# A change to a kernel

A Trainium2 kernel in raw Bass. Each change is traced through the code before it is run; then its result is given, and at the end why.

## The inputs

From the reference program:

~~~python
kernel_name = 'mk_macaron_d1_jaxref_r8_c07d61'
~~~

The reference program's inputs, by name, type and shape:

~~~text
L0_attn_resid: float32 [4, 1024, 128]
L0_attn_norm_w: float32 [128]
L0_attn_skip_w: float32 [256, 128]
L0_attn_in_w: float32 [256, 128]
L0_attn_conv_w: float32 [256, 4]
L0_attn_conv_b: float32 [256]
L0_attn_wd1: float32 [64, 256]
L0_attn_wd2: float32 [256, 64]
L0_attn_wd2_b: float32 [256]
L0_attn_wb: float32 [16, 256]
L0_attn_wc: float32 [16, 256]
L0_attn_A_log: float32 [256, 16]
L0_attn_W_D: float32 [256]
L0_attn_out_w: float32 [128, 256]
L0_ffn_centroids: float32 [8, 128]
L0_ffn_gamma: float32 [8, 128]
L0_ffn_beta: float32 [8, 128]
L0_ffn_W1: float32 [8, 512, 128]
L0_ffn_b1: float32 [8, 512]
L0_ffn_W2: float32 [8, 128, 512]
L0_ffn_b2: float32 [8, 128]
~~~

## The kernel

This version passes the check below. Parts that the changes do not touch are left out, as marked.

~~~python
from contextlib import ExitStack
import concourse.bass as bass
from concourse import mybir
ALU = mybir.AluOpType
ACT = mybir.ActivationFunctionType
F32 = mybir.dt.float32
BF16 = mybir.dt.bfloat16
I32 = mybir.dt.int32
AX = mybir.AxisListType.X
P = 128
D = 128
E = 8
F = 512
FC = F // P
TOK = 4096
NT = TOK // P
ST = NT + E - 1
GT = 3
NG = ST // GT
XR = 4
YR = 4
PK = F + FC * D + FC + 2 + D
O_W2, O_B1 = F, F + FC * D
O_G, O_B, O_B2 = O_B1 + FC, O_B1 + FC + 1, O_B1 + FC + 2
EPS = 1e-5
H2 = 2
NS = 16
R = 64
TAPS = 4
C = 512
CT = C // P
NCH = TOK // C
HIST = 4
LOOPS = (NCH - 4) // 2
assert ST % GT == 0 and NT % 4 == 0
def lin(i, k, c):
    if isinstance(i, tuple):
        reg, a, b = i
        return reg * (a * k) + (b * k + c)
    return k * i + c
def wait(eng, sem, value):
    if not isinstance(value, int) or value > 0:
        eng.wait_ge(sem, value)
def at(i, size, off=0, n=None):
    n = size if n is None else n
    v = lin(i, size, off)
    return slice(v, v + n) if isinstance(v, int) else bass.ds(v, n)
def build(nc, a, out):
    with ExitStack() as ctx:
        def sb(name, shape, dt=F32):
            return ctx.enter_context(nc.sbuf_tensor(name, shape, dt))
        def ps(name, shape):
            return ctx.enter_context(nc.psum_tensor(name, shape, F32))
        def sem(name):
            return ctx.enter_context(nc.semaphore(name))
        X = sb("X", [P, NT, D])
        wall = sb("wall", [P, E, PK])
        centT = sb("centT", [D, E])
        DA, HB, HC = 4 * H2 * C, 4 * H2 * C, 4 * H2 * C
        XHN, WCN, YSN, XSN = NT * D, 3 * PK, YR * GT * D, XR * GT * D
        region = sb("region", [P, max(DA + HB + HC, XHN + WCN + YSN + XSN)])
        xh = region[:, 0:XHN].rearrange("p (t d) -> p t d", d=D)
        wcur = region[:, XHN:XHN + WCN].rearrange("p (r w) -> p r w", w=PK)
        ys = region[:, XHN + WCN:XHN + WCN + YSN].rearrange("p (t d) -> p t d", d=D)
        dA = region[:, 0:DA].rearrange("p (r h c) -> p r h c", r=4, h=H2)
        hb = region[:, DA:DA + HB].rearrange("p (r h c) -> p r h c", r=4, h=H2)
        hc = region[:, DA + HB:DA + HB + HC].rearrange("p (r h c) -> p r h c", r=4, h=H2)
        o = XHN + WCN + YSN
        xs = region[:, o:o + XSN].rearrange("p (t d) -> p t d", d=D)
        gath = xs
        xsT = sb("xsT", [D, 3, P])
        stat = sb("stat", [P, NT, 6])
        mom = sb("mom", [P, 4, NT])
# ... lines 74 to 88 left out
        eal = sb("eal", [P, NT])
        half_alpha = sb("half_alpha", [P, NT])
        slot_f = sb("slot_f", [P, NT])
        slot = sb("slot", [P, NT], I32)
        small = sb("small", [P, 8, E])
        nti = sb("nti", [P, 2, E], I32)
        cmp = sb("cmp", [P, ST, E])
        texf = sb("texf", [P, ST])
        tex = sb("tex", [P, ST], I32)
        ident = sb("ident", [P, P])
        upper = sb("upper", [P, P], BF16)
        ones_b = sb("ones_b", [P, P], BF16)
        ones_f = sb("ones_f", [P, NT * E])
        desc = sb("desc", [P, E])
        jcon = sb("jcon", [P, ST])
        rowsel = sb("rowsel", [P, 32])
        sel = sb("sel", [P, 32, P], BF16)
        par = sb("par", [P, 2 * NS + 7])
        alog = par[:, 0:2 * NS]
# ... lines 108 to 119 left out
        xr = sb("xr", [P, CT, D])
        xrT = sb("xrT", [D, 2, HIST + C])
        cst = sb("cst", [P, CT, 6])
        cmom = sb("cmom", [P, 4, CT])
        csm = sb("csm", [P, 11, CT])
# ... lines 125 to 135 left out
        ftT = yg
        hT = bu[:, :, :, :].rearrange("p r h c -> p (r h c)")[:, 0:3 * FC * P].rearrange(
            "p (r c t) -> p r c t", r=3, c=FC)
        carry = sb("carry", [P, NS, H2])
        bank = [ps(f"bank{i}", [P, 512]) for i in range(8)]
        tr_ps = [bank[0], bank[1]]
        sc_ps = bank[2][:, 0:NT * E].rearrange("p (t e) -> p t e", e=E)
        rank_ps, tot_ps = bank[3][:, 0:NT * E], bank[3][:, NT * E:2 * NT * E]
        xt_ps = [bank[4][:, 0:P], bank[3][:, 0:P]]
        ha_ps = [bank[5], bank[7]]
        hd_ps = [bank[6], bank[2]]
        y_ps = [bank[0][:, 0:D], bank[1][:, 0:D]]
        w_ps = [bank[0], bank[1]]
        b_ps = [bank[2], bank[3]]
        c_ps = [bank[4], bank[5]]
        acc_ps = [bank[6], bank[7]]
        rows_d = nc.dram_tensor("sorted_rows", [ST * P, D], F32, kind="Internal").ap()
        res_d = nc.dram_tensor("sorted_results", [ST * P, D], F32, kind="Internal").ap()
        rows_v = rows_d.rearrange("(t p) d -> p t d", p=P)
        res_v = res_d.rearrange("(t p) d -> p t d", p=P)
        x_v = a["x"].rearrange("(t p) d -> p t d", p=P)
        out_v = out.rearrange("(t p) d -> p t d", p=P)
        s_x = [sem(f"x_loaded{i}") for i in range(NT // 4)]
        s_par = sem("params_loaded")
        s_w = sem("expert_weights_loaded")
        s_cent = sem("centroids_loaded")
        s_zero = sem("xs_zeroed")
        s_zst = sem("rows_zeroed")
        s_pc = sem("pool_consts")
        s_dc = sem("dve_consts")
        s_ea = sem("exp_a_log")
# ... lines 167 to 170 left out
        s_xh = sem("normed_ready")
# ... lines 172 to 175 left out
        s_ez = sem("alpha_exp_done")
        s_oh = sem("onehot_ready")
        s_rank = sem("ranks_done")
        s_slot = sem("slots_ready")
        s_tex = sem("tile_experts_ready")
        s_scat = sem("rows_scattered")
        s_xs = [sem(f"sorted_loaded{i}") for i in range(NG)]
        s_xt = sem("sorted_transposed")
        s_xsT = sem("sortedT_copied")
        s_wc = sem("weights_current")
        s_h = sem("hidden_done")
        s_ra = sem("relu_act_done")
        s_rd = sem("relu_dve_done")
        s_y = sem("result_done")
        s_ys = sem("result_copied")
        s_yst = sem("results_stored")
        s_g = [sem(f"gathered{i}") for i in range(XR * GT)]
        s_x1 = sem("ffn_residual_added")
        s_out = sem("output_stored")
        s_cln = sem("m_variances_ready")
        s_cl = sem("m_logs_ready")
        s_cr = sem("m_rstd_ready")
        s_nb = sem("m_scale_bias_ready")
        s_xr = sem("m_normed_ready")
        s_u0 = sem("m_transposed")
# ... lines 201 to 234 left out
        def _(sp):
            for g in range(NT // 4):
                sp.dma_start(X[:, 4 * g:4 * g + 4, :], x_v[:, 4 * g:4 * g + 4, :]).then_inc(s_x[g], 16)
            sp.dma_start(centT[:, :], a["centT"]).then_inc(s_cent, 16)
            sp.dma_start(wall[:, :, 0:O_B2], a["experts"]).then_inc(s_w, 16)
            sp.dma_start(wall[:, :, O_B2:PK], a["b2"].partition_broadcast(P)).then_inc(s_w, 16)
            sp.wait_ge(s_zero, 1)
            for t in range(0, ST, XR * GT):
                n = min(XR * GT, ST - t)
                sp.dma_start(rows_v[:, t:t + n, :], xs[:, 0:n, :]).then_inc(s_zst, 16)
            for dst, src in ((par, "par"), (in_wT, "in_wT"), (skip_wT, "skip_wT"), (wd2T, "wd2T")):
                sp.dma_start(dst[:, :], a[src]).then_inc(s_par, 16)
            for dst, src in ((wrbcT, "wrbcT"), (out_wT, "out_wT")):
                sp.dma_start(dst[:, :, :], a[src]).then_inc(s_par, 16)
            sp.dma_start(cw[:, :, :], a["conv_wT"].partition_broadcast(P)).then_inc(s_par, 16)
            for f in range(2):
                sp.wait_ge(s_scat, 16 * NT * (f + 1))
                def load(g):
                    if g >= XR:
                        sp.wait_ge(s_xt, ST * f + GT * (g - XR + 1))
                    r = g % XR
                    sp.dma_start(xs[:, GT * r:GT * r + GT, :],
                                 rows_v[:, GT * g:GT * g + GT, :]).then_inc(s_xs[g], 16)
                for g in range(XR):
                    load(g)
                for g in range(NG):
                    sp.wait_ge(s_ys, ST * f + GT * (g + 1))
                    r = g % YR
                    sp.dma_start(res_v[:, GT * g:GT * g + GT, :],
                                 ys[:, GT * r:GT * r + GT, :]).then_inc(s_yst, 16)
                    if g + XR < NG:
                        load(g + XR)
            for g in range(NT // 4):
                sp.wait_ge(s_x1, NT + 4 * (g + 1))
                sp.dma_start(out_v[:, 4 * g:4 * g + 4, :], X[:, 4 * g:4 * g + 4, :]).then_inc(s_out, 16)
            sp.wait_ge(s_out, 16 * NT // 4)
        @block.gpsimd
        def _(pool):
            pool.memset(ident[:, :], 0.0).then_inc(s_pc, 1)
            pool.memset(upper[:, :], 0.0).then_inc(s_pc, 1)
            pool.memset(ones_b[:, :], 1.0).then_inc(s_pc, 1)
            pool.memset(ones_f[:, :], 1.0).then_inc(s_pc, 1)
            pool.memset(xrT[:, 0, 0:HIST], 0.0).then_inc(s_pc, 1)
            pool.wait_ge(s_pc, 5)
            pool.affine_select(out=ident[:, :], in_=ident[:, :], compare_op=ALU.not_equal, fill=1.0,
                               base=0, pattern=[[-1, P]], channel_multiplier=1).then_inc(s_pc, 1)
            pool.affine_select(out=upper[:, :], in_=upper[:, :], compare_op=ALU.is_ge, fill=1.0,
                               base=0, pattern=[[-1, P]], channel_multiplier=1).then_inc(s_pc, 1)
            pool.iota(desc[:, :], pattern=[[-1, E]], base=E, channel_multiplier=0,
                      allow_small_or_imprecise_dtypes=True).then_inc(s_pc, 1)
            pool.iota(jcon[:, :], pattern=[[1, ST]], base=0, channel_multiplier=0,
                      allow_small_or_imprecise_dtypes=True).then_inc(s_pc, 1)
            def scatter(f):
                pool.wait_ge(s_slot, f + 1)
                if f == 0:
                    pool.wait_ge(s_zst, 16 * -(-ST // (XR * GT)))
                pool.wait_ge(s_xh, NT * (f + 1))
                for t in range(NT):
                    pool.indirect_dma_start(rows_d, bass.IndirectOffsetOnAxis(ap=slot[:, t:t + 1], axis=0),
                                            xh[:, t, :], None).then_inc(s_scat, 16)
            def gather(f):
                pool.wait_ge(s_yst, 16 * NG * (f + 1))
                for t in range(NT):
                    r = t % (XR * GT)
                    if t >= XR * GT:
                        pool.wait_ge(s_x1, NT * f + t - XR * GT + 1)
                    pool.indirect_dma_start(gath[:, r, :], None, res_d,
                                            bass.IndirectOffsetOnAxis(ap=slot[:, t:t + 1], axis=0)
                                            ).then_inc(s_g[r], 16)
            def dtx(p, par_):
                wait(pool, s_dt, lin(p, 2, 2))
                wait(pool, s_xc, lin(p, 2, 2))
                pool.tensor_tensor(u[:, par_], dt[:, par_], xc[:, par_], ALU.mult).then_inc(s_u, 1)
            def gate(o, par_):
                wait(pool, s_yg, lin(o, 2, 2))
                wait(pool, s_sg, lin(o, 2, 2))
                pool.tensor_tensor(yg[:, :, :], yg[:, :, :], sg[:, par_], ALU.mult).then_inc(s_gate, 1)
            def window(g, par_, post, prep):
                for n in range(NS):
                    wait(pool, s_scan, lin(g, 2 * NS, 2 * n + 2))
                    wait(pool, s_cs, lin(g, NS, n + 1))
                    wait(pool, s_acc, lin(g, 2 * NS, 2 * (n - 4) + 2))
                    pool.tensor_tensor(hc[:, n % 4], hb[:, n % 4],
                                       cs[:, n % 4].unsqueeze(1).broadcast_to([P, H2, C]),
                                       ALU.mult).then_inc(s_hc, 1)
                    if n == 3 and post is not None:
                        gate(post, 1 - par_)
                    if n == 13 and prep is not None:
                        dtx(prep, 1 - par_)
            scatter(0)
            gather(0)
            dtx(0, 0)
            window(0, 0, None, 1)
            with pool.Fori(0, LOOPS) as i:
                window((i, 2, 1), 1, (i, 2, 0), (i, 2, 2))
                window((i, 2, 2), 0, (i, 2, 1), (i, 2, 3))
            for g in range(2 * LOOPS + 1, NCH):
                window(g, g % 2, g - 1, g + 1 if g + 1 < NCH else None)
            gate(NCH - 1, 1)
            scatter(1)
            gather(1)
        @block.scalar
        def _(act):
            nc.scalar.preload_act_table_set("natural_log_exp_and_others")
            def ffn(f):
                act.wait_ge(s_lnin, f + 1)
                nc.scalar.activation(lnl[:, :, :], lnin[:, :, :], ACT.Ln).then_inc(s_lnl, 1)
                act.wait_ge(s_lnl, f + 1)
                nc.scalar.activation(rst[:, :, :], lnl[:, :, :], ACT.Exp, scale=-0.5).then_inc(s_rst, 1)
                for g in range(NT // 4):
                    act.wait_ge(s_trA, NT // 4 * f + g + 1)
                    if g >= 2:
                        act.wait_ge(s_sc, NT // 4 * f + g - 1)
                    nc.scalar.activation(ftT[:, g % 2], tr_ps[g % 2][:, :], ACT.Copy).then_inc(s_ftT, 1)
                if f == 0:
                    act.wait_ge(s_par, 16 * 7)
                    nc.scalar.activation(expA[:, :], alog, ACT.Exp).then_inc(s_ea, 1)
                act.wait_ge(s_z, f + 1)
                nc.scalar.activation(eal[:, :], zal[:, :], ACT.Exp, scale=-1.0).then_inc(s_ez, 1)
                def tile(j, s):
                    wait(act, s_xt, lin(j, 1, ST * f + 1))
                    wait(act, s_wc, lin(j, 1, ST * f + 1))
                    wait(act, s_h, lin(j, 1, ST * f - 2))
                    nc.scalar.activation(xsT[:, s % GT], xt_ps[s % 2], ACT.Identity,
                                         scale=wcur[:, s % GT, O_G:O_G + 1],
                                         bias=wcur[:, s % GT, O_B:O_B + 1]).then_inc(s_xsT, 1)
                def relu(j, s):
                    wait(act, s_h, lin(j, 1, ST * f + 1))
                    wait(act, s_y, lin(j, 1, ST * f - 2))
                    for c in (0, 1):
                        nc.scalar.activation(hT[:, s % GT, c], ha_ps[s % 2][:, P * c:P * c + P], ACT.Relu,
                                             bias=wcur[:, s % GT, O_B1 + c:O_B1 + c + 1]).then_inc(s_ra, 1)
                U = 2 * GT
                tile(0, 0)
                for j in range(U):
                    tile(j + 1, j + 1)
                    relu(j, j)
                with act.Fori(1, ST // U) as i:
                    for s in range(U):
                        tile((i, U, s + 1), s + 1)
                        relu((i, U, s), s)
                for j in range(ST // U * U, ST):
                    if j + 1 < ST:
                        tile(j + 1, j + 1)
                    relu(j, j)
            def prep_norm(p):
                wait(act, s_cln, lin(p, 1, 1))
                nc.scalar.activation(csm[:, 2:4, :], csm[:, 0:2, :], ACT.Ln).then_inc(s_cl, 1)
                wait(act, s_cl, lin(p, 1, 1))
                nc.scalar.activation(csm[:, 4:6, :], csm[:, 2:4, :], ACT.Exp, scale=-0.5).then_inc(s_cr, 1)
# ... lines 385 to 435 left out
            def early(a, q, n):
                if n == 8:
                    prep_norm(a)
                if n == 10:
                    prep_xr(a)
                if n == 12:
                    prep_xrT(a, q)
# ... lines 443 to 449 left out
            def window(g, q, a, b):
                for n in range(NS):
                    if n + 2 < NS:
                        decay(g, q, n + 2)
                    elif b is not None:
                        decay(b, 1 - q, n + 2 - NS)
                    if n + 1 < NS:
                        copy_c(g, n + 1)
                    elif b is not None:
                        copy_c(b, 0)
                    if b is not None:
                        late(b, 1 - q, n)
                    if a is not None:
                        early(a, q, n)
# ... lines 464 to 481 left out
        def _(pe):
            mm = nc.tensor.matmul
            def ffn(f):
                pe.wait_ge(s_pc, 9)
                if f == 0:
                    pe.wait_ge(s_cent, 16)
                def scores(g):
                    pe.wait_ge(s_ftT, NT // 4 * f + g + 1)
                    for k in range(4):
                        last = mm(sc_ps[:, 4 * g + k, :], ftT[:, g % 2, P * k:P * k + P], centT[:, :],
                                  start=True, stop=True)
                    last.then_inc(s_sc, 1)
                for g in range(NT // 4):
                    pe.wait_ge(s_xh, NT * f + 4 * (g + 1))
                    if g >= 2:
                        pe.wait_ge(s_ftT, NT // 4 * f + g - 1)
                    for k in range(4):
                        last = nc.tensor.transpose(tr_ps[g % 2][:, P * k:P * k + P], xh[:, 4 * g + k, :], ident[:, :])
                    last.then_inc(s_trA, 1)
                    if g >= 1:
                        scores(g - 1)
                scores(NT // 4 - 1)
                pe.wait_ge(s_oh, f + 1)
                oh_v = oh[:, :, :].rearrange("p e t -> p (e t)")
                mm(rank_ps, upper[:, :], oh_v, start=True, stop=True)
                mm(tot_ps, ones_b[:, :], oh_v, start=True, stop=True).then_inc(s_rank, 1)
                def transpose(j):
                    if j % GT == 0:
                        pe.wait_ge(s_xs[j // GT], 16 * (f + 1))
                    wait(pe, s_xsT, ST * f + j - 1)
                    nc.tensor.transpose(xt_ps[j % 2], xs[:, j % (XR * GT), :], ident[:, :]).then_inc(s_xt, 1)
                def hidden(j):
                    pe.wait_ge(s_wc, ST * f + j + 1)
                    pe.wait_ge(s_xsT, ST * f + j + 1)
                    wait(pe, s_ra, 2 * (ST * f + j) - 2)
                    wait(pe, s_rd, 2 * (ST * f + j) - 2)
                    for c in range(FC):
                        to = (ha_ps if c < 2 else hd_ps)[j % 2]
                        last = mm(to[:, P * (c % 2):P * (c % 2) + P], wcur[:, j % GT, P * c:P * c + P],
                                  xsT[:, j % GT], start=True, stop=True)
                    last.then_inc(s_h, 1)
                def result(j):
                    pe.wait_ge(s_ra, 2 * (ST * f + j) + 2)
                    pe.wait_ge(s_rd, 2 * (ST * f + j) + 2)
                    wait(pe, s_ys, ST * f + j - 1)
                    for c in range(FC):
                        last = mm(y_ps[j % 2], hT[:, j % GT, c],
                                  wcur[:, j % GT, O_W2 + D * c:O_W2 + D * c + D],
                                  start=(c == 0), stop=(c == FC - 1))
                    last.then_inc(s_y, 1)
                transpose(0)
                for j in range(ST):
                    if j + 1 < ST:
                        transpose(j + 1)
                    hidden(j)
                    if j >= 1:
                        result(j - 1)
                result(ST - 1)
# ... lines 540 to 601 left out
            def early(a, q, n):
                if n == 12:
                    p_transpose(a)
                if n >= 12:
                    p_conv(a, q, 0, (n - 12,))
# ... lines 607 to 616 left out
            def window(g, q, a, b, o):
                for n in range(NS):
                    if n + 1 < NS:
                        bcast(g, q, n + 1)
                    elif b is not None:
                        bcast(b, 1 - q, 0)
                    if n >= 2:
                        summed(g, n - 2)
                    elif o is not None:
                        summed(o, NS + n - 2)
                    if b is not None:
                        late(b, 1 - q, n)
                    if o is not None and n in (7, 8):
                        if b is None:
                            wait(pe, s_rz, lin(g, 2, 2))
                            wait(pe, s_abs, lin(g, 2, 2))
                        project(o, (0, 1) if n == 7 else (2, 3))
                    if a is not None:
                        early(a, q, n)
# ... lines 636 to 655 left out
        def _(dve):
            v = nc.vector
            chain = [0]
            def link(ins):
                chain[0] += 1
                ins.then_inc(own, 1)
                dve.wait_ge(own, chain[0])
            def bc(ap, axis, shape):
                return ap.unsqueeze(axis).broadcast_to(shape)
            v.memset(bcs[:, :, :], 0.0).then_inc(s_dc, 1)
            v.memset(xs[:, :, :], 0.0).then_inc(s_zero, 1)
            def consts():
                dve.wait_ge(s_pc, 9)
                link(v.tensor_reduce(rowsel[:, :], ident[:, :].rearrange("p (j n) -> p n j", j=4), AX, ALU.add))
                for k in range(4):
                    v.tensor_copy(sel[:, 8 * k:8 * k + 8, :],
                                  bc(rowsel[:, 8 * k:8 * k + 8], 2, [P, 8, P])).then_inc(s_dc, 1)
                dve.wait_ge(s_par, 16 * 7)
                dve.wait_ge(s_ea, 1)
                v.tensor_scalar(negA[:, :], expA[:, :], -1.0, None, ALU.mult).then_inc(s_dc, 1)
                link(v.tensor_scalar(in_wT[:, :], in_wT[:, :], norm_w, None, ALU.mult))
                v.tensor_scalar(skip_wT[:, :], skip_wT[:, :], norm_w, None, ALU.mult).then_inc(s_dc, 1)
                for k in range(TAPS):
                    v.tensor_tensor(cw[:, k], cw[:, k], in_wT[:, :], ALU.mult).then_inc(s_dc, 1)
# ... lines 680 to 689 left out
            def ffn(f):
# ... lines 691 to 739 left out
                link(v.tensor_tensor(pos, pos, bc(small[:, 5], 2, [P, E, NT]), ALU.add))
                link(v.tensor_tensor(pos, pos, oh[:, :, :], ALU.mult))
                link(v.tensor_reduce(slot_f[:, :], pos.rearrange("p e t -> p t e"), AX, ALU.add))
                v.tensor_copy(slot[:, :], slot_f[:, :]).then_inc(s_slot, 1)
                link(v.tensor_tensor(cmp[:, :, :], bc(small[:, 3], 1, [P, ST, E]), bc(jcon[:, :], 2, [P, ST, E]),
                                     ALU.is_le))
                link(v.tensor_reduce(texf[:, :], cmp[:, :, :], AX, ALU.add))
                link(v.tensor_scalar(tex[:, :], texf[:, :], float(E - 1), None, ALU.min))
                dve.wait_ge(s_ez, f + 1)
                link(v.tensor_scalar(eal[:, :], eal[:, :], 1.0, None, ALU.add))
                link(v.reciprocal(eal[:, :], eal[:, :]))
                link(v.tensor_scalar(half_alpha[:, :], eal[:, :], 0.5, None, ALU.mult))
# ... lines 752 to 758 left out
                def fetch(j, s):
                    e = dve.value_load(tex[0:1, at(j, 1)], min_val=0, max_val=E - 1)
                    wait(dve, s_y, lin(j, 1, ST * f - 2))
                    wait(dve, s_ys, lin(j, 1, ST * f - 2))
                    v.tensor_copy(wcur[:, s, :], wall[:, bass.ds(e, 1), :].rearrange("p o w -> p (o w)")
                                  ).then_inc(s_wc, 1)
                def relu(j, s):
                    wait(dve, s_h, lin(j, 1, ST * f + 1))
                    wait(dve, s_y, lin(j, 1, ST * f - 2))
                    for c in (2, 3):
                        v.tensor_scalar(hT[:, s, c], hd_ps[j % 2][:, P * (c - 2):P * (c - 2) + P],
                                        wcur[:, s, O_B1 + c:O_B1 + c + 1], 0.0,
                                        ALU.add, ALU.max).then_inc(s_rd, 1)
                def result(j, s, g):
                    wait(dve, s_y, lin(j, 1, ST * f + 1))
                    if s == 0 and g >= YR:
                        dve.wait_ge(s_yst, 16 * (NG * f + g - YR + 1))
                    v.tensor_tensor(ys[:, GT * (g % YR) + s, :], y_ps[j % 2],
                                    wcur[:, s, O_B2:PK], ALU.add).then_inc(s_ys, 1)
                fetch(0, 0)
                fetch(1, 1)
                for g in range(NG):
                    for s in range(GT):
                        j = GT * g + s
                        relu(j, s)
                        if j >= 1:
                            result(j - 1, (s - 1) % GT, (j - 1) // GT)
                        if j + 2 < ST:
                            fetch(j + 2, (s + 2) % GT)
                result(ST - 1, GT - 1, NG - 1)
                for t in range(NT):
                    r = t % (XR * GT)
                    uses = -(-NT // (XR * GT)) if r < NT % (XR * GT) or NT % (XR * GT) == 0 else NT // (XR * GT)
                    dve.wait_ge(s_g[r], 16 * (uses * f + t // (XR * GT) + 1))
                    v.scalar_tensor_tensor(out=X[:, t, :], in0=gath[:, r, :], scalar=half_alpha[:, t:t + 1],
                                           in1=X[:, t, :], op0=ALU.mult, op1=ALU.add).then_inc(s_x1, 1)
            KN = 11
            own2 = s_own2
# ... lines 797 to 824 left out
            def late(b, q, n):
                if n in (7, 8, 9):
                    prep_split(b, q, n - 7)
                if n in (11, 12, 13):
                    prep_dt(b, q, n - 11)
            def step(ins, p, k):
                ins.then_inc(own2, 1)
                wait(dve, own2, lin(p, KN, k))
            def prep_norm(p):
                wait(dve, s_cr, lin(p, 1, 1))
                step(v.tensor_tensor(csm[:, 7], csm[:, 4], csm[:, 5], ALU.mult), p, 8)
                step(v.tensor_tensor(csm[:, 8], csm[:, 4], cmom[:, 0], ALU.mult), p, 9)
                step(v.tensor_scalar(csm[:, 9], csm[:, 4], 1.0, None, ALU.add), p, 10)
                wait(dve, s_u0, lin(p, 1, 0))
                for k in range(CT):
                    ins = v.tensor_scalar(xr[:, k, :], X[:, at(p, CT, k, 1), :].rearrange("p o d -> p (o d)"),
                                          cmom[:, 0, k:k + 1], csm[:, 7, k:k + 1], ALU.subtract, ALU.mult)
                ins.then_inc(s_xr, 1)
                for k in range(CT):
                    xk = X[:, at(p, CT, k, 1), :].rearrange("p o d -> p (o d)")
                    ins = v.tensor_scalar(xk, xk, csm[:, 9, k:k + 1], csm[:, 8, k:k + 1], ALU.mult, ALU.subtract)
                step(ins, p, 11)
            def prep_split(p, q, k):
                mid = slice(96, 128)
                if k == 0:
                    wait(dve, s_hi, lin(p, 1, 1))
                    wait(dve, s_dtc, lin(p, 1, 1))
                    step3(v.tensor_tensor(bcr[mid, :], w_ps[0][mid, :], bcs[mid, q], ALU.subtract), p, 1)
                elif k == 1:
                    step3(v.tensor_copy(bcs[mid, q], bcr[mid, :]), p, 2)
                else:
                    v.tensor_tensor(bcs[0:32, q], bcr[mid, :], bcs[mid, q], ALU.subtract).then_inc(s_split, 1)
            def step3(ins, p, k):
                ins.then_inc(s_own3, 1)
                wait(dve, s_own3, lin(p, 2, k))
# ... lines 860 to 877 left out
            def save_carry(g, n):
                wait(dve, s_scan, lin(g, 2 * NS, 2 * n + 2))
                v.tensor_copy(carry[:, n, :], hb[:, n % 4, :, C - 1]).then_inc(s_car, 1)
# ... lines 881 to 902 left out
            def window(g, q, a, b, o):
                for n in range(NS):
                    if q == 0 and n >= 1:
                        save_carry(g, n - 1)
                    if n == 2 and o is not None:
                        post_read(o, 1 - q)
                    if n + 1 < NS:
                        dtxb(g, q, n + 1)
                    elif b is not None:
                        dtxb(b, 1 - q, 0)
                    scan(g, q, n)
                    if b is not None:
                        late(b, 1 - q, n)
                    if a is not None:
                        early(a, q, n)
                    if n == 9 and o is not None:
                        post_add(o)
                if q == 0:
                    save_carry(g, NS - 1)
            ffn(0)
            for n in range(NS):
                early(0, 0, n)
            for n in range(NS):
                late(0, 0, n)
# ... lines 927 to 938 left out
def kernel(**inputs):
# ... lines 940 to 945 left out
    def halves(w):
        return w.reshape(2, 128, -1).transpose(1, 0, 2)
# ... lines 948 to 969 left out
    aps = {k: nc.dram_tensor("in_" + k, x.shape, mybir.dt.float32, kind="ExternalInput").ap() for k, x in arrays.items()}
    out = nc.dram_tensor("out_y", (4096, 128), mybir.dt.float32, kind="ExternalOutput").ap()
# ... lines 972 to 975 left out
~~~

## The check

Each version is built for the chip and then run in the instruction-level simulator with its race detector on. The run must end, and the outputs must be finite and agree with the reference within bounds. A version can fail by a data race, a semaphore race, a deadlock, NaN or inf, wrong values, a read of memory that it has not written, or a refusal by the build. The simulator fills memory that was never written with NaN and refuses most reads of bytes that still belong to an earlier tile.

## Change 1, to the kernel above

~~~diff
--- before.py
+++ after.py
@@ -15,10 +15,10 @@
 TOK = 4096
 NT = TOK // P
 ST = NT + E - 1
-GT = 3
-NG = ST // GT
-XR = 4
-YR = 4
+WR = 3
+XR = 12
+YR = 12
+AHEAD = 8
 PK = F + FC * D + FC + 2 + D
 O_W2, O_B1 = F, F + FC * D
 O_G, O_B, O_B2 = O_B1 + FC, O_B1 + FC + 1, O_B1 + FC + 2
@@ -32,7 +32,8 @@
 NCH = TOK // C
 HIST = 4
 LOOPS = (NCH - 4) // 2
-assert ST % GT == 0 and NT % 4 == 0
+U = 6
+assert NT % 4 == 0 and XR % U == 0 and YR % U == 0
 def lin(i, k, c):
     if isinstance(i, tuple):
         reg, a, b = i
@@ -45,6 +46,8 @@
     n = size if n is None else n
     v = lin(i, size, off)
     return slice(v, v + n) if isinstance(v, int) else bass.ds(v, n)
+def uses(r, ring):
+    return -(-(ST - r) // ring)
 def build(nc, a, out):
     with ExitStack() as ctx:
         def sb(name, shape, dt=F32):
@@ -57,17 +60,17 @@
         wall = sb("wall", [P, E, PK])
         centT = sb("centT", [D, E])
         DA, HB, HC = 4 * H2 * C, 4 * H2 * C, 4 * H2 * C
-        XHN, WCN, YSN, XSN = NT * D, 3 * PK, YR * GT * D, XR * GT * D
+        XHN, WCN, YSN, XSN = NT * D, WR * PK, YR * D, XR * D
         region = sb("region", [P, max(DA + HB + HC, XHN + WCN + YSN + XSN)])
         xh = region[:, 0:XHN].rearrange("p (t d) -> p t d", d=D)
+        back = xh
         wcur = region[:, XHN:XHN + WCN].rearrange("p (r w) -> p r w", w=PK)
         ys = region[:, XHN + WCN:XHN + WCN + YSN].rearrange("p (t d) -> p t d", d=D)
+        o = XHN + WCN + YSN
+        xs = region[:, o:o + XSN].rearrange("p (t d) -> p t d", d=D)
         dA = region[:, 0:DA].rearrange("p (r h c) -> p r h c", r=4, h=H2)
         hb = region[:, DA:DA + HB].rearrange("p (r h c) -> p r h c", r=4, h=H2)
         hc = region[:, DA + HB:DA + HB + HC].rearrange("p (r h c) -> p r h c", r=4, h=H2)
-        o = XHN + WCN + YSN
-        xs = region[:, o:o + XSN].rearrange("p (t d) -> p t d", d=D)
-        gath = xs
         xsT = sb("xsT", [D, 3, P])
         stat = sb("stat", [P, NT, 6])
         mom = sb("mom", [P, 4, NT])
@@ -89,7 +92,11 @@
         eal = sb("eal", [P, NT])
         half_alpha = sb("half_alpha", [P, NT])
         slot_f = sb("slot_f", [P, NT])
-        slot = sb("slot", [P, NT], I32)
+        slot = sb("slot", [P, 3, NT], I32)
+        slot_tp = sb("slot_tp", [P, 2, NT])
+        inv_sb = sb("inv_sb", [P, 5, ST])
+        gidx = sb("gidx", [P, ST], I32)
+        sidx = sb("sidx", [P, ST], I32)
         small = sb("small", [P, 8, E])
         nti = sb("nti", [P, 2, E], I32)
         cmp = sb("cmp", [P, ST, E])
@@ -101,6 +108,10 @@
         ones_f = sb("ones_f", [P, NT * E])
         desc = sb("desc", [P, E])
         jcon = sb("jcon", [P, ST])
+        placecon = sb("placecon", [P, P], BF16)
+        tcon = sb("tcon", [P, NT])
+        pcon = sb("pcon", [P, 1])
+        sparecon = sb("sparecon", [P, ST])
         rowsel = sb("rowsel", [P, 32])
         sel = sb("sel", [P, 32, P], BF16)
         par = sb("par", [P, 2 * NS + 7])
@@ -136,9 +147,14 @@
         ftT = yg
         hT = bu[:, :, :, :].rearrange("p r h c -> p (r h c)")[:, 0:3 * FC * P].rearrange(
             "p (r c t) -> p r c t", r=3, c=FC)
+        place_oh = u[:, :, :, :].rearrange("p r h c -> p (r h c)").bitcast(BF16)[:, 0:NT * P].rearrange(
+            "p (t q) -> p t q", q=P)
+        tile_oh = dt[:, :, :, :].rearrange("p r h c -> p (r h c)").bitcast(BF16)[:, 0:NT * 3 * ST].rearrange(
+            "p (t k j) -> p t k j", k=3, j=ST)
         carry = sb("carry", [P, NS, H2])
         bank = [ps(f"bank{i}", [P, 512]) for i in range(8)]
         tr_ps = [bank[0], bank[1]]
+        inv_ps = bank[2][:, 0:2 * ST]
         sc_ps = bank[2][:, 0:NT * E].rearrange("p (t e) -> p t e", e=E)
         rank_ps, tot_ps = bank[3][:, 0:NT * E], bank[3][:, NT * E:2 * NT * E]
         xt_ps = [bank[4][:, 0:P], bank[3][:, 0:P]]
@@ -149,18 +165,17 @@
         b_ps = [bank[2], bank[3]]
         c_ps = [bank[4], bank[5]]
         acc_ps = [bank[6], bank[7]]
-        rows_d = nc.dram_tensor("sorted_rows", [ST * P, D], F32, kind="Internal").ap()
-        res_d = nc.dram_tensor("sorted_results", [ST * P, D], F32, kind="Internal").ap()
+        rows_d = nc.dram_tensor("normed_rows", [TOK, D], F32, kind="Internal").ap()
+        res_d = nc.dram_tensor("results", [TOK + ST * P, D], F32, kind="Internal").ap()
         rows_v = rows_d.rearrange("(t p) d -> p t d", p=P)
-        res_v = res_d.rearrange("(t p) d -> p t d", p=P)
+        res_v = res_d[0:TOK, :].rearrange("(t p) d -> p t d", p=P)
         x_v = a["x"].rearrange("(t p) d -> p t d", p=P)
         out_v = out.rearrange("(t p) d -> p t d", p=P)
         s_x = [sem(f"x_loaded{i}") for i in range(NT // 4)]
         s_par = sem("params_loaded")
         s_w = sem("expert_weights_loaded")
         s_cent = sem("centroids_loaded")
-        s_zero = sem("xs_zeroed")
-        s_zst = sem("rows_zeroed")
+        s_rows = sem("normed_stored")
         s_pc = sem("pool_consts")
         s_dc = sem("dve_consts")
         s_ea = sem("exp_a_log")
@@ -176,10 +191,10 @@
         s_ez = sem("alpha_exp_done")
         s_oh = sem("onehot_ready")
         s_rank = sem("ranks_done")
-        s_slot = sem("slots_ready")
-        s_tex = sem("tile_experts_ready")
-        s_scat = sem("rows_scattered")
-        s_xs = [sem(f"sorted_loaded{i}") for i in range(NG)]
+        s_place = sem("place_onehots_ready")
+        s_inv = sem("slots_turned_round")
+        s_idx = sem("indices_ready")
+        s_xs = [sem(f"gathered{i}") for i in range(XR)]
         s_xt = sem("sorted_transposed")
         s_xsT = sem("sortedT_copied")
         s_wc = sem("weights_current")
@@ -188,8 +203,8 @@
         s_rd = sem("relu_dve_done")
         s_y = sem("result_done")
         s_ys = sem("result_copied")
-        s_yst = sem("results_stored")
-        s_g = [sem(f"gathered{i}") for i in range(XR * GT)]
+        s_yst = [sem(f"scattered{i}") for i in range(YR)]
+        s_g = [sem(f"results_loaded{i}") for i in range(NT // 4)]
         s_x1 = sem("ffn_residual_added")
         s_out = sem("output_stored")
         s_cln = sem("m_variances_ready")
@@ -236,34 +251,22 @@
             for g in range(NT // 4):
                 sp.dma_start(X[:, 4 * g:4 * g + 4, :], x_v[:, 4 * g:4 * g + 4, :]).then_inc(s_x[g], 16)
             sp.dma_start(centT[:, :], a["centT"]).then_inc(s_cent, 16)
-            sp.dma_start(wall[:, :, 0:O_B2], a["experts"]).then_inc(s_w, 16)
-            sp.dma_start(wall[:, :, O_B2:PK], a["b2"].partition_broadcast(P)).then_inc(s_w, 16)
-            sp.wait_ge(s_zero, 1)
-            for t in range(0, ST, XR * GT):
-                n = min(XR * GT, ST - t)
-                sp.dma_start(rows_v[:, t:t + n, :], xs[:, 0:n, :]).then_inc(s_zst, 16)
             for dst, src in ((par, "par"), (in_wT, "in_wT"), (skip_wT, "skip_wT"), (wd2T, "wd2T")):
                 sp.dma_start(dst[:, :], a[src]).then_inc(s_par, 16)
             for dst, src in ((wrbcT, "wrbcT"), (out_wT, "out_wT")):
                 sp.dma_start(dst[:, :, :], a[src]).then_inc(s_par, 16)
             sp.dma_start(cw[:, :, :], a["conv_wT"].partition_broadcast(P)).then_inc(s_par, 16)
             for f in range(2):
-                sp.wait_ge(s_scat, 16 * NT * (f + 1))
-                def load(g):
-                    if g >= XR:
-                        sp.wait_ge(s_xt, ST * f + GT * (g - XR + 1))
-                    r = g % XR
-                    sp.dma_start(xs[:, GT * r:GT * r + GT, :],
-                                 rows_v[:, GT * g:GT * g + GT, :]).then_inc(s_xs[g], 16)
-                for g in range(XR):
-                    load(g)
-                for g in range(NG):
-                    sp.wait_ge(s_ys, ST * f + GT * (g + 1))
-                    r = g % YR
-                    sp.dma_start(res_v[:, GT * g:GT * g + GT, :],
-                                 ys[:, GT * r:GT * r + GT, :]).then_inc(s_yst, 16)
-                    if g + XR < NG:
-                        load(g + XR)
+                for g in range(NT // 4):
+                    sp.wait_ge(s_xh, NT * f + 4 * (g + 1))
+                    sp.dma_start(rows_v[:, 4 * g:4 * g + 4, :], xh[:, 4 * g:4 * g + 4, :]).then_inc(s_rows, 16)
+                if f == 0:
+                    sp.dma_start(wall[:, :, 0:O_B2], a["experts"]).then_inc(s_w, 16)
+                    sp.dma_start(wall[:, :, O_B2:PK], a["b2"].partition_broadcast(P)).then_inc(s_w, 16)
+                for r in range(YR):
+                    sp.wait_ge(s_yst[r], 16 * uses(r, YR) * (f + 1))
+                for g in range(NT // 4):
+                    sp.dma_start(back[:, 4 * g:4 * g + 4, :], res_v[:, 4 * g:4 * g + 4, :]).then_inc(s_g[g], 16)
             for g in range(NT // 4):
                 sp.wait_ge(s_x1, NT + 4 * (g + 1))
                 sp.dma_start(out_v[:, 4 * g:4 * g + 4, :], X[:, 4 * g:4 * g + 4, :]).then_inc(s_out, 16)
@@ -282,25 +285,30 @@
                                base=0, pattern=[[-1, P]], channel_multiplier=1).then_inc(s_pc, 1)
             pool.iota(desc[:, :], pattern=[[-1, E]], base=E, channel_multiplier=0,
                       allow_small_or_imprecise_dtypes=True).then_inc(s_pc, 1)
-            pool.iota(jcon[:, :], pattern=[[1, ST]], base=0, channel_multiplier=0,
-                      allow_small_or_imprecise_dtypes=True).then_inc(s_pc, 1)
-            def scatter(f):
-                pool.wait_ge(s_slot, f + 1)
-                if f == 0:
-                    pool.wait_ge(s_zst, 16 * -(-ST // (XR * GT)))
-                pool.wait_ge(s_xh, NT * (f + 1))
-                for t in range(NT):
-                    pool.indirect_dma_start(rows_d, bass.IndirectOffsetOnAxis(ap=slot[:, t:t + 1], axis=0),
-                                            xh[:, t, :], None).then_inc(s_scat, 16)
-            def gather(f):
-                pool.wait_ge(s_yst, 16 * NG * (f + 1))
-                for t in range(NT):
-                    r = t % (XR * GT)
-                    if t >= XR * GT:
-                        pool.wait_ge(s_x1, NT * f + t - XR * GT + 1)
-                    pool.indirect_dma_start(gath[:, r, :], None, res_d,
-                                            bass.IndirectOffsetOnAxis(ap=slot[:, t:t + 1], axis=0)
-                                            ).then_inc(s_g[r], 16)
+            for con, n, step, base, mult in ((jcon, ST, 1, 0, 0), (placecon, P, 1, 0, 0), (tcon, NT, 1, 0, 0),
+                                             (pcon, 1, 0, 1, 1), (sparecon, ST, P, TOK + 1, 1)):
+                pool.iota(con[:, :], pattern=[[step, n]], base=base, channel_multiplier=mult,
+                          allow_small_or_imprecise_dtypes=True).then_inc(s_pc, 1)
+            def route(f):
+                pool.wait_ge(s_rows, 16 * (NT // 4) * (f + 1))
+                pool.wait_ge(s_idx, f + 1)
+                def gather(j):
+                    r = j % XR
+                    wait(pool, s_xt, ST * f + j - XR + 1)
+                    pool.indirect_dma_start(xs[:, r, :], None, rows_d,
+                                            bass.IndirectOffsetOnAxis(ap=gidx[:, j:j + 1], axis=0)
+                                            ).then_inc(s_xs[r], 16)
+                def scatter(j):
+                    r = j % YR
+                    pool.wait_ge(s_ys, ST * f + j + 1)
+                    pool.indirect_dma_start(res_d, bass.IndirectOffsetOnAxis(ap=sidx[:, j:j + 1], axis=0),
+                                            ys[:, r, :], None).then_inc(s_yst[r], 16)
+                for j in range(AHEAD):
+                    gather(j)
+                for j in range(ST):
+                    if j + AHEAD < ST:
+                        gather(j + AHEAD)
+                    scatter(j)
             def dtx(p, par_):
                 wait(pool, s_dt, lin(p, 2, 2))
                 wait(pool, s_xc, lin(p, 2, 2))
@@ -321,8 +329,7 @@
                         gate(post, 1 - par_)
                     if n == 13 and prep is not None:
                         dtx(prep, 1 - par_)
-            scatter(0)
-            gather(0)
+            route(0)
             dtx(0, 0)
             window(0, 0, None, 1)
             with pool.Fori(0, LOOPS) as i:
@@ -331,8 +338,7 @@
             for g in range(2 * LOOPS + 1, NCH):
                 window(g, g % 2, g - 1, g + 1 if g + 1 < NCH else None)
             gate(NCH - 1, 1)
-            scatter(1)
-            gather(1)
+            route(1)
         @block.scalar
         def _(act):
             nc.scalar.preload_act_table_set("natural_log_exp_and_others")
@@ -355,16 +361,15 @@
                     wait(act, s_xt, lin(j, 1, ST * f + 1))
                     wait(act, s_wc, lin(j, 1, ST * f + 1))
                     wait(act, s_h, lin(j, 1, ST * f - 2))
-                    nc.scalar.activation(xsT[:, s % GT], xt_ps[s % 2], ACT.Identity,
-                                         scale=wcur[:, s % GT, O_G:O_G + 1],
-                                         bias=wcur[:, s % GT, O_B:O_B + 1]).then_inc(s_xsT, 1)
+                    nc.scalar.activation(xsT[:, s % WR], xt_ps[s % 2], ACT.Identity,
+                                         scale=wcur[:, s % WR, O_G:O_G + 1],
+                                         bias=wcur[:, s % WR, O_B:O_B + 1]).then_inc(s_xsT, 1)
                 def relu(j, s):
                     wait(act, s_h, lin(j, 1, ST * f + 1))
                     wait(act, s_y, lin(j, 1, ST * f - 2))
                     for c in (0, 1):
-                        nc.scalar.activation(hT[:, s % GT, c], ha_ps[s % 2][:, P * c:P * c + P], ACT.Relu,
-                                             bias=wcur[:, s % GT, O_B1 + c:O_B1 + c + 1]).then_inc(s_ra, 1)
-                U = 2 * GT
+                        nc.scalar.activation(hT[:, s % WR, c], ha_ps[s % 2][:, P * c:P * c + P], ACT.Relu,
+                                             bias=wcur[:, s % WR, O_B1 + c:O_B1 + c + 1]).then_inc(s_ra, 1)
                 tile(0, 0)
                 for j in range(U):
                     tile(j + 1, j + 1)
@@ -482,7 +487,7 @@
         def _(pe):
             mm = nc.tensor.matmul
             def ffn(f):
-                pe.wait_ge(s_pc, 9)
+                pe.wait_ge(s_pc, 13)
                 if f == 0:
                     pe.wait_ge(s_cent, 16)
                 def scores(g):
@@ -505,11 +510,15 @@
                 oh_v = oh[:, :, :].rearrange("p e t -> p (e t)")
                 mm(rank_ps, upper[:, :], oh_v, start=True, stop=True)
                 mm(tot_ps, ones_b[:, :], oh_v, start=True, stop=True).then_inc(s_rank, 1)
+                for t in range(NT):
+                    pe.wait_ge(s_place, NT * f + t + 1)
+                    last = mm(inv_ps, place_oh[:, t, :], tile_oh[:, t, 0:2, :].rearrange("p k j -> p (k j)"),
+                              start=(t == 0), stop=(t == NT - 1))
+                last.then_inc(s_inv, 1)
                 def transpose(j):
-                    if j % GT == 0:
-                        pe.wait_ge(s_xs[j // GT], 16 * (f + 1))
+                    pe.wait_ge(s_xs[j % XR], 16 * (uses(j % XR, XR) * f + j // XR + 1))
                     wait(pe, s_xsT, ST * f + j - 1)
-                    nc.tensor.transpose(xt_ps[j % 2], xs[:, j % (XR * GT), :], ident[:, :]).then_inc(s_xt, 1)
+                    nc.tensor.transpose(xt_ps[j % 2], xs[:, j % XR, :], ident[:, :]).then_inc(s_xt, 1)
                 def hidden(j):
                     pe.wait_ge(s_wc, ST * f + j + 1)
                     pe.wait_ge(s_xsT, ST * f + j + 1)
@@ -517,16 +526,16 @@
                     wait(pe, s_rd, 2 * (ST * f + j) - 2)
                     for c in range(FC):
                         to = (ha_ps if c < 2 else hd_ps)[j % 2]
-                        last = mm(to[:, P * (c % 2):P * (c % 2) + P], wcur[:, j % GT, P * c:P * c + P],
-                                  xsT[:, j % GT], start=True, stop=True)
+                        last = mm(to[:, P * (c % 2):P * (c % 2) + P], wcur[:, j % WR, P * c:P * c + P],
+                                  xsT[:, j % WR], start=True, stop=True)
                     last.then_inc(s_h, 1)
                 def result(j):
                     pe.wait_ge(s_ra, 2 * (ST * f + j) + 2)
                     pe.wait_ge(s_rd, 2 * (ST * f + j) + 2)
                     wait(pe, s_ys, ST * f + j - 1)
                     for c in range(FC):
-                        last = mm(y_ps[j % 2], hT[:, j % GT, c],
-                                  wcur[:, j % GT, O_W2 + D * c:O_W2 + D * c + D],
+                        last = mm(y_ps[j % 2], hT[:, j % WR, c],
+                                  wcur[:, j % WR, O_W2 + D * c:O_W2 + D * c + D],
                                   start=(c == 0), stop=(c == FC - 1))
                     last.then_inc(s_y, 1)
                 transpose(0)
@@ -663,9 +672,8 @@
             def bc(ap, axis, shape):
                 return ap.unsqueeze(axis).broadcast_to(shape)
             v.memset(bcs[:, :, :], 0.0).then_inc(s_dc, 1)
-            v.memset(xs[:, :, :], 0.0).then_inc(s_zero, 1)
             def consts():
-                dve.wait_ge(s_pc, 9)
+                dve.wait_ge(s_pc, 13)
                 link(v.tensor_reduce(rowsel[:, :], ident[:, :].rearrange("p (j n) -> p n j", j=4), AX, ALU.add))
                 for k in range(4):
                     v.tensor_copy(sel[:, 8 * k:8 * k + 8, :],
@@ -740,11 +748,30 @@
                 link(v.tensor_tensor(pos, pos, bc(small[:, 5], 2, [P, E, NT]), ALU.add))
                 link(v.tensor_tensor(pos, pos, oh[:, :, :], ALU.mult))
                 link(v.tensor_reduce(slot_f[:, :], pos.rearrange("p e t -> p t e"), AX, ALU.add))
-                v.tensor_copy(slot[:, :], slot_f[:, :]).then_inc(s_slot, 1)
+                link(v.tensor_copy(slot[:, 0], slot_f[:, :]))
+                v.tensor_scalar(slot[:, 1], slot[:, 0], P.bit_length() - 1, None, ALU.logical_shift_right)
+                link(v.tensor_scalar(slot[:, 2], slot[:, 0], P - 1, None, ALU.bitwise_and))
+                link(v.tensor_copy(slot_tp[:, :, :], slot[:, 1:3, :]))
+                link(v.tensor_tensor(tile_oh[:, :, 2], bc(slot_tp[:, 0], 2, [P, NT, ST]),
+                                     bc(jcon[:, :], 1, [P, NT, ST]), ALU.is_equal))
+                v.tensor_scalar(tile_oh[:, :, 0], tile_oh[:, :, 2], pcon[:, 0:1], None, ALU.mult)
+                link(v.tensor_tensor(tile_oh[:, :, 1], tile_oh[:, :, 2], bc(tcon[:, :], 2, [P, NT, ST]), ALU.mult))
+                for t in range(NT):
+                    v.tensor_scalar(place_oh[:, t, :], placecon[:, :], slot_tp[:, 1, t:t + 1], None,
+                                    ALU.is_equal).then_inc(s_place, 1)
                 link(v.tensor_tensor(cmp[:, :, :], bc(small[:, 3], 1, [P, ST, E]), bc(jcon[:, :], 2, [P, ST, E]),
                                      ALU.is_le))
                 link(v.tensor_reduce(texf[:, :], cmp[:, :, :], AX, ALU.add))
                 link(v.tensor_scalar(tex[:, :], texf[:, :], float(E - 1), None, ALU.min))
+                dve.wait_ge(s_inv, f + 1)
+                link(v.tensor_copy(inv_sb[:, 0:2, :].rearrange("p k j -> p (k j)"), inv_ps))
+                link(v.scalar_tensor_tensor(out=inv_sb[:, 2], in0=inv_sb[:, 1], scalar=float(P), in1=inv_sb[:, 0],
+                                            op0=ALU.mult, op1=ALU.add))
+                link(v.tensor_scalar(inv_sb[:, 3], inv_sb[:, 2], 0.0, None, ALU.is_equal))
+                link(v.tensor_tensor(inv_sb[:, 4], inv_sb[:, 3], sparecon[:, :], ALU.mult))
+                link(v.scalar_tensor_tensor(out=sidx[:, :], in0=inv_sb[:, 2], scalar=-1.0, in1=inv_sb[:, 4],
+                                            op0=ALU.add, op1=ALU.add))
+                v.tensor_scalar(gidx[:, :], inv_sb[:, 2], -1.0, 0.0, ALU.add, ALU.max).then_inc(s_idx, 1)
                 dve.wait_ge(s_ez, f + 1)
                 link(v.tensor_scalar(eal[:, :], eal[:, :], 1.0, None, ALU.add))
                 link(v.reciprocal(eal[:, :], eal[:, :]))
@@ -769,28 +796,24 @@
                         v.tensor_scalar(hT[:, s, c], hd_ps[j % 2][:, P * (c - 2):P * (c - 2) + P],
                                         wcur[:, s, O_B1 + c:O_B1 + c + 1], 0.0,
                                         ALU.add, ALU.max).then_inc(s_rd, 1)
-                def result(j, s, g):
-                    wait(dve, s_y, lin(j, 1, ST * f + 1))
-                    if s == 0 and g >= YR:
-                        dve.wait_ge(s_yst, 16 * (NG * f + g - YR + 1))
-                    v.tensor_tensor(ys[:, GT * (g % YR) + s, :], y_ps[j % 2],
-                                    wcur[:, s, O_B2:PK], ALU.add).then_inc(s_ys, 1)
+                def result(j):
+                    dve.wait_ge(s_y, ST * f + j + 1)
+                    r = j % YR
+                    wait(dve, s_yst[r], 16 * (uses(r, YR) * f + j // YR))
+                    v.tensor_tensor(ys[:, r, :], y_ps[j % 2], wcur[:, j % WR, O_B2:PK], ALU.add).then_inc(s_ys, 1)
                 fetch(0, 0)
                 fetch(1, 1)
-                for g in range(NG):
-                    for s in range(GT):
-                        j = GT * g + s
-                        relu(j, s)
-                        if j >= 1:
-                            result(j - 1, (s - 1) % GT, (j - 1) // GT)
-                        if j + 2 < ST:
-                            fetch(j + 2, (s + 2) % GT)
-                result(ST - 1, GT - 1, NG - 1)
+                for j in range(ST):
+                    relu(j, j % WR)
+                    if j >= 1:
+                        result(j - 1)
+                    if j + 2 < ST:
+                        fetch(j + 2, (j + 2) % WR)
+                result(ST - 1)
                 for t in range(NT):
-                    r = t % (XR * GT)
-                    uses = -(-NT // (XR * GT)) if r < NT % (XR * GT) or NT % (XR * GT) == 0 else NT // (XR * GT)
-                    dve.wait_ge(s_g[r], 16 * (uses * f + t // (XR * GT) + 1))
-                    v.scalar_tensor_tensor(out=X[:, t, :], in0=gath[:, r, :], scalar=half_alpha[:, t:t + 1],
+                    if t % 4 == 0:
+                        dve.wait_ge(s_g[t // 4], 16 * (f + 1))
+                    v.scalar_tensor_tensor(out=X[:, t, :], in0=back[:, t, :], scalar=half_alpha[:, t:t + 1],
                                            in1=X[:, t, :], op0=ALU.mult, op1=ALU.add).then_inc(s_x1, 1)
             KN = 11
             own2 = s_own2
@@ -830,20 +853,6 @@
             def step(ins, p, k):
                 ins.then_inc(own2, 1)
                 wait(dve, own2, lin(p, KN, k))
-            def prep_norm(p):
-                wait(dve, s_cr, lin(p, 1, 1))
-                step(v.tensor_tensor(csm[:, 7], csm[:, 4], csm[:, 5], ALU.mult), p, 8)
-                step(v.tensor_tensor(csm[:, 8], csm[:, 4], cmom[:, 0], ALU.mult), p, 9)
-                step(v.tensor_scalar(csm[:, 9], csm[:, 4], 1.0, None, ALU.add), p, 10)
-                wait(dve, s_u0, lin(p, 1, 0))
-                for k in range(CT):
-                    ins = v.tensor_scalar(xr[:, k, :], X[:, at(p, CT, k, 1), :].rearrange("p o d -> p (o d)"),
-                                          cmom[:, 0, k:k + 1], csm[:, 7, k:k + 1], ALU.subtract, ALU.mult)
-                ins.then_inc(s_xr, 1)
-                for k in range(CT):
-                    xk = X[:, at(p, CT, k, 1), :].rearrange("p o d -> p (o d)")
-                    ins = v.tensor_scalar(xk, xk, csm[:, 9, k:k + 1], csm[:, 8, k:k + 1], ALU.mult, ALU.subtract)
-                step(ins, p, 11)
             def prep_split(p, q, k):
                 mid = slice(96, 128)
                 if k == 0:
@@ -920,6 +929,7 @@
                 if q == 0:
                     save_carry(g, NS - 1)
             ffn(0)
+            dve.wait_ge(s_x1, NT)
             for n in range(NS):
                 early(0, 0, n)
             for n in range(NS):
~~~

### Trace

1. The hunks in order.
- Constants: `GT`, `NG` go; `WR=3`, `XR=YR=12`, `AHEAD=8`, `U=6`, and `uses(r, ring)` come.
- Region: `xs` is carved earlier, `back = xh` replaces `gath = xs`.
- New tiles: `slot` [P,3,NT], `slot_tp`, `inv_sb`, `gidx`, `sidx`, `placecon`, `tcon`, `pcon`, `sparecon`. Aliases `place_oh` on `u`, `tile_oh` on `dt`; `inv_ps` in bank 2.
- DRAM: `rows_d` holds TOK rows, `res_d` TOK+ST*P rows.
- Semaphores: `s_rows`, `s_place`, `s_inv`, `s_idx`, rings `s_xs`, `s_yst`, and `s_g` of 8. Zeroing, slot and scatter semaphores go.
- SP: stores normed rows, loads `wall` later, loads `back`.
- Pool: five iotas, then `route(f)`.
- ACT: `WR` replaces `GT`.
- PE: `s_pc` 13, 32 inversion matmuls, new `s_xs` waits.
- DVE: no `xs` memset; index arithmetic; a new `result`; final add from `back`; `prep_norm` removed; `dve.wait_ge(s_x1, NT)` added.

2. Sizes. PK = 512+512+4+2+128 = 1158, so WCN = 3474. The ffn side is 4096+3474+1536+1536 = 10642 words, the scan side 12288, so `region` keeps its size. `xs` spans 9106 to 10642. New tiles add about 2.1 KB per partition; the full total cannot be formed from the printed lines.

3. Do the aliases fit? `u` and `dt` are declared in unseen lines; indexing `u[:, par_]` and four-index slicing beside H2 and C suggest 2*2*512 fp32 = 4096 bf16. `place_oh` needs 32*128 = 4096, exactly that. `tile_oh` needs 32*3*39 = 3744. Both fit on that reading.

4. Pool constants. Five memsets, two selects, `desc` and five iotas give 13, the value PE and `consts` wait for. DVE's use of `pcon` and `tcon` lies after it needs the ranks, and PE raised `s_rank` only after `pe.wait_ge(s_pc, 13)`. `placecon` holds 0..127, exact in bf16.

5. Arithmetic by hand. Token (t=5, p=9) in slot 300: shift by 7 gives tile 2, mask by 127 gives place 44. `tile_oh[9,5,0,2]` = 10 and `tile_oh[9,5,1,2]` = 5; `place_oh[9,5,44]` = 1. The matmul puts 10 and 5 at partition 44, columns 2 and 39+2. Then 5*128+10 = 650, and `gidx` = 649 = 5*128+9. Values to 128 are exact in bf16, and each slot has one contributor. An empty place has 0: `gidx` = max(-1,0) = 0; `sidx` = -1 + 4097 + 128j + q = 4096+128j+q. The largest is 4096+4991 = 9087, inside 9088 rows. Real destinations lie in 0..4095, so no index repeats within a scatter, and every row that `res_v` reads is written once.

6. Operand legality. The shift and mask read and write I32, and raw-bit integer operations are what the Trainium skill's page on DVE scalar operands calls exact. `inv_ps` is a single PSUM input to a copy. The matmul takes bf16 operands, 128 stationary columns and 78 fp32 output columns in one bank. Closed.

7. Same-engine dependencies. The shift into `slot[:, 1]` has no increment of its own; the mask after it is linked. Does the linked wait cover both? The skill describes VectorE's queue as strict FIFO and says the next op does not start until the pipe empties, so the mask's completion follows the shift's. The same holds for `tile_oh[:, :, 0]` before the linked write of `[:, :, 1]`. Each later reader has a linked wait.

8. Inversion group. `start=(t == 0)` opens and `stop=(t == NT - 1)` closes; no other matmul runs between. PE waits NT*f+1 up to NT*f+32, against 32 increments per ffn. Bank 2 previously held scores, consumed before `s_oh`. Next writer is `hidden(1)`, which waits `s_wc` ≥ 2. DVE reaches `fetch(1,1)` only after the linked copy from `inv_ps`. The bank is safe. Bank 3's rank reads precede `s_idx`, hence the gather and `transpose(1)`.

9. Gather ring. `uses(0)` = 4, `uses(2)` = 4, `uses(3)` = 3. Trip j=0: `s_xs[0]` ≥ 16. j=20: slot 8 ≥ 32. j=38: slot 2 ≥ 64. In f=1, j=0 waits 16*5 = 80. Overwrite: `gather(12)` waits `s_xt` ≥ 1, exactly tile 0's transpose; `gather(38)` waits 27, tile 26. For f=1, `gather(2)` waits only 30 while slot 2 last held tile 38. Pool has by then waited `s_idx` ≥ 2, which follows PE's second inversion and so every f=0 transpose. The wider wait closes it.

10. Scatter ring. `scatter(j)` waits `s_ys` ≥ ST*f+j+1. `result(12)` waits `s_yst[0]` ≥ 16; f=1 `result(0)` waits 64, all four uses. SP waits 16*uses*(f+1) for each slot before reading `res_v`. One scatter at most is outstanding per semaphore, as the next reuse awaits the earlier through DVE.

11. Could the queues cycle? Pool at step j issues `gather(j+8)`, waiting `s_xt` ≥ j-3, then `scatter(j)`. `transpose(j+1)` needs a gather issued at step j-7, behind `scatter(j-8)`, which needs result j-8; PE has issued `result(j-2)` by then. DVE's `result(j)` needs scatter j-12. No loop. The last trips issue no further gather.

12. SP order. `s_w` now comes after the f=0 row stores, which need `s_xh` up to 32. The `s_w` wait itself is in unseen lines; the printed first use of `wall` is `fetch`, after routing. `s_par` and `s_cent` are issued before any `s_xh` wait. `s_rows` is waited only at its totals 128 and 256, as DMA completion requires.

13. `back` over `xh`. The row stores finish before Pool gathers, and all scatters finish before `back` is loaded; PE's transposes of `xh` are upstream too. `s_g[g]` gets 16 per ffn and DVE waits 16*(f+1). The new danger is `dA`, words 0..4095: ACT's decay overwrites `back`. DVE now has `dve.wait_ge(s_x1, NT)` before `early`, and ACT's `prep_norm` waits `s_cln`, produced from the mixer moments. That orders the reads first. The rewriting of `rows_d` and `res_d` in f=1 is downstream of these.

14. `u` and `dt` in f=1. The final scans consume `dA`, whose producer read `dt`; Pool's `s_u` follows its read of `dt`; DVE is the consumer of `u`. DVE enters `ffn(1)` behind those. After ffn(0), dt's and u's mixer producers follow PE's inversion through `s_inv` and `s_cln`.

15. Removed DVE `prep_norm`. It waited `s_cr` and `s_u0` and raised `s_xr` and `own2` steps 8 to 11. If DVE's unseen `early` called it, the name would be gone. The printed ACT `early` calls a separate `prep_xr(a)`, and an existing `s_nb` ("m_scale_bias_ready") is raised nowhere in the removed body. That suggests ACT produces `xr` and this body was unused. The printed lines do not prove it; DVE's `early` is left out, so no finding rests here.

16. ACT loop. U=6 divides by WR=3 and by 2, so slot phases hold in `Fori(1, 6)`; tiles 36 to 38 follow statically. Space and the hidden call remain as residual risks.

17. Weighing. No fault follows from a printed line. The riskiest new access is DVE's read of `back` against ACT's `dA`, closed by the wait for `s_cln` in ACT's `prep_norm` before the mixer. The forecast is a pass, with the removed `prep_norm` as the chief uncertainty.

Verdict before the run: it passes the check (chance of passing: 77 in 100).

### Result

The version passed the check.

## Why change 1 passed

A near version failed with a data race:

~~~text
RaceCondition: Single-core race (core 0)
READ(X) without proper synchronization with prior op WRITE(X) which is DVE instruction #355, but this READ is only synchronized with DVE instructions through #354.
[cut]
~~~

From that version to this one:

~~~diff
--- before.py
+++ after.py
@@ -930,4 +930,5 @@
                     save_carry(g, NS - 1)
             ffn(0)
+            dve.wait_ge(s_x1, NT)
             for n in range(NS):
                 early(0, 0, n)
~~~

The easiest break is the handover of `X` from `ffn(0)` to `early`. DVE's last loop writes `out=X[:, t, :]` with `.then_inc(s_x1, 1)`, and `early(0, 0, n)` follows.

The before-kernel was protected through the gather ring. `gather` waited on `s_x1` for `NT * f + t - XR * GT + 1`, and DVE then waited on `s_g[r]`. At t=31 that proves 31-12+1 = 20 adds complete, so `X` tiles 0 to 19.

Change 1 loads `back` in bulk. Its `s_g` waits depend on the scatters and carry no information about the adds.

The near version lacked only `dve.wait_ge(s_x1, NT)` and failed on a READ of `X` synchronized through #354, not the write #355. The reader is likely a DVE read in `early(0, 0, n)`, on the first chunk; that body is left out. With 32 increments, one per add, the wait for `NT` = 32 covers every tile.

The rule comes from the message, and the Trainium skill's VectorE page agrees: program order and the DRAIN do not make a same-engine read-after-write safe. The simulator pass does not settle behaviour on the chip (not run).

The trace in hindsight. The forecast was right. Step 13 picked the deciding line but tied it to `back` against ACT's `dA`. The near version's message names `X`, a hazard that no step examined, so step 17's reason is incomplete.

Step 7 is false at "the next op does not start until the pipe empties". The Trainium skill says a next op that is not held starts earlier. The result does not show whether that shift and mask are ordered on the chip.

Steps 3, 12, 14 and 15 rested partly on left-out lines. The pass settles the building doubts: the alias sizes, the space and the removed `prep_norm`. It also reports no race from the moved `s_w` load or the `u` and `dt` aliases.

To carry over. When a ring whose refill waited on a consumer's semaphore is replaced by a bulk load, list what else that wait ordered, such as the same engine's later reads of the consumer's output, and check that a completion wait still covers them.
